# A change to a kernel

A Trainium2 kernel in raw Bass. Each change is traced through the code before it is run; then its result is given, and at the end why.

## The inputs

The reference program's inputs, by name, type and shape:

~~~text
x: float32 [8, 256, 256]
ctx_1024: float32 [8, 120, 256]
L0_attn_Wq: float32 [256, 1024]
L0_attn_Wk: float32 [256, 1024]
L0_attn_Wv: float32 [256, 1024]
L0_attn_Wo: float32 [1024, 256]
L0_attn_bo: float32 [256]
L0_xattn_Wq: float32 [256, 256]
L0_xattn_Wk: float32 [256, 256]
L0_xattn_Wv: float32 [256, 256]
L0_xattn_gru_wih: float32 [768, 256]
L0_xattn_gru_whh: float32 [768, 256]
L0_xattn_gru_bih: float32 [768]
L0_xattn_gru_bhh: float32 [768]
L0_xattn_slot_norm_w: float32 [256]
L0_xattn_input_norm_w: float32 [256]
L0_ffn_gate_w: float32 [256, 8]
L0_ffn_gate_b: float32 [8]
L0_ffn_sh_w1: float32 [256, 1024]
L0_ffn_sh_b1: float32 [1024]
L0_ffn_sh_w2: float32 [1024, 256]
L0_ffn_sh_b2: float32 [256]
L0_ffn_ew1: float32 [8, 256, 1024]
L0_ffn_eb1: float32 [8, 1024]
L0_ffn_ew2: float32 [8, 1024, 256]
L0_ffn_eb2: float32 [8, 256]
~~~

## The kernel

This version passes the check below. Parts that the changes do not touch are left out, as marked.

~~~python
import itertools
from contextlib import ExitStack
import concourse.bass as bass
from concourse import mybir
F32 = mybir.dt.float32
F16 = mybir.dt.float16
BF16 = mybir.dt.bfloat16
U32 = mybir.dt.uint32
I32 = mybir.dt.int32
ALU = mybir.AluOpType
ACT = mybir.ActivationFunctionType
AX = mybir.AxisListType.X
P = 128
WS = 64.0
# ... lines 15 to 26 left out
def decoder_layer(nc, a, out):
    PE, SC, VE, PO, SY = nc.tensor, nc.scalar, nc.vector, nc.gpsimd, nc.sync
    NB, S, D = a["x"].shape
    M = a["ctx_1024"].shape[1]
    INNER = a["L0_attn_Wq"].shape[1]
    HD = 64
    E, _, I = a["L0_ffn_ew1"].shape
    T = NB * S
    NT, DC, IC = T // P, D // P, I // P
    PAIRS = INNER // P
    ITEMS = NB * PAIRS
    DOUBLES = PAIRS // 2
    STAGES = NB * DOUBLES
    G3 = 3 * D
    GT = 512
    NG = T // GT
# ... lines 43 to 50 left out
    with top:
        def sb(ctx, name, shape, dt=F32):
            return ctx.enter_context(nc.sbuf_tensor(name, shape, dt))
        def sem(name):
            return top.enter_context(nc.semaphore(name))
        STAGED = 3
        ps = top.enter_context(nc.psum_tensor("ps", [P, 8, 512], F32))
# ... lines 58 to 128 left out
        def context_loads():
# ... lines 130 to 141 left out
            for n, (dst, src) in enumerate(loads):
                SY.dma_start(dst, src, allow_slow_non_contiguous=n >= 6).then_inc(xw_in, 16)
# ... lines 144 to 150 left out
        wst = [sb(held, f"wst{i}", [P, DC * INNER]) for i in range(4)]
        wqkv = [sb(held, f"wqkv{i}", [P, DC, 3, INNER], F16) for i in range(2)]
        wihT = part(wst[0], 0, DC * G3).rearrange("p (c n) -> p c n", c=DC)
        sqc = part(wst[1], 0, D)
        wb = part(wst[2], 0, DC * G3).rearrange("p (c n) -> p c n", c=DC)
        wa = part(wst[2], 4 * DC * G3, DC * D).rearrange("p (c n) -> p c n", c=DC)
        pnT = part(wst[3], 0, DC * NB * M).rearrange("p (c n) -> p c n", c=DC)
        wbh = [part(wst[0], 2 * DC * G3 * i, DC * G3, F16).rearrange("p (c n) -> p c n", c=DC) for i in range(2)]
        pnh = [part(wst[1], 2 * DC * NB * M * i, DC * NB * M, F16).rearrange("p (c n) -> p c n", c=DC) for i in range(2)]
        vw = [w[:, :, :, :].rearrange("p c k n -> p (c k n)").rearrange("p (b n) -> p b n", b=NB) for w in wqkv]
# ... lines 161 to 167 left out
        def prep_tensor(n):
# ... lines 169 to 171 left out
            elif n <= KEYS:
# ... lines 173 to 180 left out
            elif n < CONTEXTS:
# ... lines 182 to 187 left out
            elif n < FOLDS:
# ... lines 189 to 195 left out
            elif n < KEYS:
# ... lines 197 to 213 left out
        def prep_vector(n):
            bank = ps[:, 6, :]
            VE.wait_ge(xw_mm, n + 1)
            if n < TURNS:
# ... lines 218 to 220 left out
                src = bank if s < 2 else bank.rearrange("p (c n) -> p c n", c=DC)
                if k == 0:
                    if s == 0:
                        VE.wait_ge(w_lo, 13)
                    VE.tensor_copy(cols(wihT), src).then_inc(xw_out, 1)
                else:
                    VE.tensor_scalar(cols(whh[0]), src, WS, None, ALU.mult).then_inc(xw_hi, 1)
                    VE.wait_ge(xw_hi, s + 1)
                    VE.scalar_tensor_tensor(cols(whh[1]), src, WS, cols(whh[0]), ALU.mult,
                                            ALU.subtract).then_inc(xw_out, 1)
            elif n < CONTEXTS:
# ... lines 232 to 234 left out
            elif n < FOLDS:
# ... lines 236 to 248 left out
        def context_biases():
# ... lines 250 to 254 left out
            VE.tensor_scalar(snw[:, :], nw[:, 1, :], XSCALE * WS, None, ALU.mult).then_inc(bias_done, 1)
            VE.wait_ge(bias_done, 4)
        def context_squares(b):
            if b == 0:
                SC.wait_ge(xw_in, 16 * NLOAD)
                SC.wait_ge(w_lo, 13)
# ... lines 261 to 272 left out
        FOLDED = [(wb, wbh, r, slice(0, G3), WS) for r in range(DC)] + [
            (pnT, pnh, r, slice(k * half, (k + 1) * half), 1.0) for k in range(2) for r in range(DC)]
        FOLDED_AT = {26: (0,), 27: (1,), 28: (2,), 29: (3, 4), 30: (5,)}
        def folded_high(q):
            src, parts, r, cols, scale = FOLDED[q]
            if q == 0:
                PO.wait_ge(xw_out, FOLDS)
            PO.tensor_scalar(parts[0][:, r, cols], src[:, r, cols], scale, None, ALU.mult).then_inc(c_made, 1)
        def folded_low(q):
            src, parts, r, cols, scale = FOLDED[q]
            VE.wait_ge(c_made, 1 + q + 1)
            VE.scalar_tensor_tensor(parts[1][:, r, cols], src[:, r, cols], scale, parts[0][:, r, cols], ALU.mult,
# ... lines 285 to 287 left out
        def vw_tensor(i):
            b, k = i // 2, i % 2
            before = [q for q in range(i) if vw_bank(q) == vw_bank(i)]
            if before:
                PE.wait_ge(vw_lo, before[-1] + 1)
            elif i == 0:
                PE.wait_ge(h_out, SHARES_MADE - KEYS)
                PE.wait_ge(xw_out, KEYS + len(FOLDED))
            elif i == 1:
                PE.wait_ge(qk_out, ITEMS)
            elif i < 4:
                PE.wait_ge(pT_out, 2 * STAGES)
            else:
                PE.wait_ge(o_hi, STAGES)
                PE.wait_ge(o_lo, STAGES)
# ... lines 303 to 314 left out
        sh = [[part(wst[2 + g], 2 * DC * GT * i, DC * GT, F16).rearrange("p (c n) -> p c n", c=DC) for i in range(2)]
              for g in range(2)]
        sq = part(wst[2], 4 * DC * GT, DC * GT).rearrange("p (c n) -> p c n", c=DC)
        sqs = part(wst[3], 4 * DC * GT, GT)
# ... lines 319 to 392 left out
        w_in, x_in = loaded[0:4], loaded[4:7]
        with ExitStack() as c:
            wo = [sb(c, f"wo{i}", [P, PAIRS, D], F16) for i in range(2)]
# ... lines 396 to 398 left out
            v_sb = [sb(c, f"v{i}", [P, S // P, 2, P]) for i in range(2)]
            prob = [sb(c, f"prob{i}", [P, 4, 384]) for i in range(2)]
            pT = sb(c, "pT", [P, 4, 384])
            oT = [sb(c, f"oT{i}", [P, PAIRS, S], F16) for i in range(2)]
            nmx, den, rden = ([sb(c, f"{k}{u}", [P, 4, 2]) for u in range(2)] for k in ("nmx", "den", "rden"))
            bst = sb(c, "bst", [P, 2, 6])
            mv = sb(c, "mv", [P, 2, 2])
            ve = sb(c, "ve", [P, 2])
            rstd = sb(c, "rstd", [P, 2])
            warm = sb(c, "warm", [P, 1])
            piece = [sb(c, f"piece{u}", [P, I]) for u in range(STAGED)]
            parted = [sb(c, f"parted{u}", [P, 2 * I], F16) for u in range(STAGED)]
# ... lines 411 to 417 stand in the diff
            qk_out, v_out, masked, exped = (sem(k) for k in ("qk_out", "v_out", "masked", "exped"))
            recip, normed, pT_out, o_hi, o_lo = (
                sem(k) for k in ("recip", "normed", "pT_out", "o_hi", "o_lo"))
            y_added, y_stat, y_rstd, y_out = (sem(k) for k in ("y_added", "y_stat", "y_rstd", "y_out"))
            nc.all_engine_barrier()
            FIRST, LAST = -2, STAGES
            WARM = 16
# ... lines 425 to 434 stand in the diff
                return t[:, :, COLS[h]]
            def query_tile(t):
                return slice(0, P) if t == 0 else slice(P, 3 * P)
            def batch_ending(j):
                return j // DOUBLES - 1 if j >= DOUBLES and j % DOUBLES == 0 else None
            def batch_turned(j):
                return j // DOUBLES + X_EARLY if j % DOUBLES == 1 and j // DOUBLES + X_EARLY < NB else None
            def input_bank(b):
                return 7 if b == 0 else 6
            SHARES_FROM = 8
            def share_at(j):
                n = j - SHARES_FROM
# ... lines 447 to 452 left out
            low_shares, high_at, made = {}, {}, 0
            for j in range(LOW_FROM, STAGES):
                for place, n in enumerate(room(j)):
                    n = min(n, LOW_SHARES * PIECES - made)
                    low_shares[j, place] = range(made, made + n)
                    for q in range(PIECES):
                        if made <= LOW_SHARES * q < made + n:
                            high_at.setdefault(j - 1, []).append(q)
# ... lines 461 to 468 left out
            def piece_place(q):
                src = piece_source(q)
                return piece[q % STAGED][:, :].rearrange("p (k n) -> p k n", k=src.shape[1])
# ... lines 472 to 477 left out
            def piece_high(q):
                SC.wait_ge(p_in[q % STAGED], 16 * (q // STAGED + 1))
                if q >= STAGED:
                    SC.wait_ge(p_out[q % STAGED], 16 * (q // STAGED))
                SC.mul(piece_part(q, 0), like_part(q), WS).then_inc(p_hi, 1)
            def piece_low(n):
# ... lines 484 to 490 left out
                VE.scalar_tensor_tensor(share(piece_part(q, 1)), share(like_part(q)), WS, share(piece_part(q, 0)), ALU.mult,
# ... lines 492 to 499 left out
            def attention_sync():
                xv = a["x"].rearrange("b (t p) d -> p (b t) d", p=P)
                wv = {k: a[f"L0_attn_W{k}"].rearrange("(c p) n -> p c n", p=P) for k in "qkv"}
                into = [w[:, :].rearrange("p (c n) -> p c n", c=DC) for w in wst]
                SY.dma_start(xs[:, 0:2, :], xv[:, 0:2, :]).then_inc(x_in[0], 16)
                SY.dma_start(into[WK][:, :, COLS[0]], wv["k"][:, :, COLS[0]]).then_inc(w_in[WK], 16)
                SY.dma_start(xs[:, 2:4, :], xv[:, 2:4, :]).then_inc(x_in[1], 16)
                for h, landed in ((1, w_more), (2, w_rest)):
                    for n, k in ((WQ, "q"), (WK, "k"), (WV, "v")):
                        SY.dma_start(into[n][:, :, COLS[h]], wv[k][:, :, COLS[h]]).then_inc(landed, 16)
                SY.dma_start(wst[WO][:, :].rearrange("p (s n) -> p s n", s=PAIRS),
                             a["L0_attn_Wo"].rearrange("(s p) n -> p s n", p=P)).then_inc(w_in[WO], 16)
# ... lines 512 to 518 left out
                SY.dma_start(rows_x[0:P, :], zrow[:, :]).then_inc(zeroed, 16)
                SY.dma_start(back_y[0:P, :], zrow[:, 0:D]).then_inc(zeroed, 16)
                for q in range(PIECES + STAGED - 1):
                    if PIECES_EARLY <= q < PIECES:
                        piece_load(q)
                    if q >= STAGED - 1:
                        piece_store(q - STAGED + 1)
                for q in range(PIECES - STAGED, PIECES):
                    SY.wait_ge(p_out[q % STAGED], 16 * (q // STAGED + 1))
            def attention_loads():
                wv = {k: a[f"L0_attn_W{k}"].rearrange("(c p) n -> p c n", p=P) for k in "qkv"}
                into = [w[:, :].rearrange("p (c n) -> p c n", c=DC) for w in wst]
                SC.dma_start(into[WQ][:, :, COLS[0]], wv["q"][:, :, COLS[0]]).then_inc(w_in[WQ], 16)
# ... lines 532 to 537 stand in the diff
                    PO.wait_ge(recip, 2 * m + p + 1)
                    for h in (2 * p, 2 * p + 1):
                        for t in range(2):
                            r = query_tile(t)
                            PO.tensor_scalar(prob[u][:, h, r], prob[u][:, h, r], rden[u][:, h, t:t + 1],
                                             1.0, ALU.mult, ALU.mult).then_inc(normed, 1)
                def add_bias(b):
                    PO.wait_ge(x_turned, b + 1)
                    PO.wait_ge(bo_in, 16)
                    rows = xs[:, 2 * b:2 * b + 2, :]
                    PO.tensor_tensor(rows, rows, bo[:, :].unsqueeze(1).broadcast_to((P, 2, D)),
                                     ALU.add).then_inc(bo_added, 1)
# ... lines 550 to 555 stand in the diff
                    if 0 <= j + 1 < STAGES:
                        normalise(j + 1, 0)
                        normalise(j + 1, 1)
                    if batch_ending(j) is not None and j < LAST:
                        root(batch_ending(j))
                    if j == 8:
                        context_root()
                    for q in FOLDED_AT.get(j, ()):
                        folded_high(q)
                square_sums(0)
                root(NB - 1)
                slot_root(0)
                PO.wait_ge(zeroed, 32)
            def attention_tensor():
# ... lines 570 to 580 left out
                def turn_prob(m):
                    for p in range(2):
                        if m + 1 < STAGES:
                            PE.wait_ge(masked, 8 * (m + 1) + 4 * (p + 1))
# ... lines 585 to 590 left out
                def project_qk(n):
                    b, cols = n // PAIRS, slice(n % PAIRS * P, n % PAIRS * P + P)
                    if n >= 1:
                        PE.wait_ge(qk_out, n)
                    if n % PAIRS == 0:
                        PE.wait_ge(x_hi, b + 1)
                        PE.wait_ge(x_lo, b + 1)
                    for k in range(2):
                        if n == 0:
                            PE.wait_ge(w_lo, k + 1)
                        if n == 2:
                            PE.wait_ge(w_lo, k + 4)
                        if n == PAIRS // 2:
                            PE.wait_ge(w_lo, k + 7)
                        w = [[wqkv[h][:, ch, k, cols] for h in range(2)] for ch in range(DC)]
                        x = [[batch_xT(h, b)[:, ch, :] for h in range(2)] for ch in range(DC)]
                        mm = split_matmuls(PE, ps[:, 0, k * S:(k + 1) * S], list(zip(w, x)))
                    mm.then_inc(qk_mm, 1)
                def scores(m):
                    if m >= 2:
                        PE.wait_ge(pT_out, 2 * (m - 1))
                    for p in range(2):
                        PE.wait_ge(qk_out, 2 * m + p + 1)
                        for t in range(2):
                            for h in range(2):
                                r = slice(HD * h, HD * h + HD)
                                mm = PE.matmul(ps[:, 2 + 2 * p + h, query_tile(t)], qk[p][r, 0, t * P:t * P + P],
                                               qk[p][r, 1, 0:(t + 1) * P], start=True, stop=True)
                        mm.then_inc(s_mm, 1)
                def weigh_values(m):
                    PE.wait_ge(pT_out, 2 * (m + 1))
                    PE.wait_ge(v_out, min(m + 2, STAGES))
                    for p in range(2):
                        for t, key, at in ((0, 0, 0), (1, 0, P), (1, 1, 2 * P)):
                            for h in range(2):
                                r = slice(HD * h, HD * h + HD)
                                mm = PE.matmul(ps[r, 1, (2 * p + t) * P:(2 * p + t) * P + P], v_sb[m % 2][:, key, p, r],
# ... lines 628 to 630 left out
                def project_v(m):
                    b, at = m // DOUBLES, m % DOUBLES * 2 * P
                    if m == 0:
                        PE.wait_ge(w_lo, 3)
# ... lines 635 to 637 left out
                    elif m == 1:
                        PE.wait_ge(v_out, 1)
                    if m == 1:
                        PE.wait_ge(w_lo, 6)
                    if m == DOUBLES // 2:
                        PE.wait_ge(w_lo, 9)
                    for t in range(S // P):
                        x = [[batch_xT(h, b)[:, ch, t * P:t * P + P] for h in range(2)] for ch in range(DC)]
                        w = [[wqkv[h][:, ch, 2, at:at + 2 * P] for h in range(2)] for ch in range(DC)]
                        mm = split_matmuls(PE, ps[:, 1, t * 2 * P:(t + 1) * 2 * P], list(zip(x, w)))
                    mm.then_inc(v_mm, 1)
                def output_projection(m):
# ... lines 650 to 652 left out
                    if b == 0:
                        PE.wait_ge(w_lo, 10 + slot // 2)
# ... lines 655 to 657 left out
                    elif b >= 1 and slot == 0:
                        PE.wait_ge(y_added, b)
                    for t in range(2):
                        o = [[oT[h][:, s, t * P:t * P + P] for h in range(2)] for s in (slot, slot + 1)]
                        w = [[wo[h][:, s, :] for h in range(2)] for s in (slot, slot + 1)]
                        mm = split_matmuls(PE, ps[:, 7, t * D:t * D + D], list(zip(o, w)), first=slot == 0 and t == 0,
                                           last=slot == PAIRS - 2, skip_group_check=True)
# ... lines 665 to 671 left out
                for j in range(FIRST, LAST + 1):
                    if 0 <= j + 1 < STAGES:
                        scores(j + 1)
                    if 0 <= j - 1 < STAGES:
# ... lines 676 to 678 left out
                        if j == STAGES - 1:
                            prep_tensor(share_at(j))
                        weigh_values(j - 1)
                    if j + 2 < STAGES:
                        project_qk(2 * (j + 2))
                    if share_at(j) is not None and j < STAGES - 1:
# ... lines 685 to 691 left out
                    if 0 <= j < STAGES:
                        turn_prob(j)
                    if 0 <= j - 1 < STAGES:
                        output_projection(j - 1)
                    if j + 2 < STAGES:
                        project_qk(2 * (j + 2) + 1)
                    if j == FIRST:
                        turn_inputs(1)
                    if batch_turned(j) is not None:
                        PE.wait_ge(x_hi, batch_turned(j))
                        PE.wait_ge(x_lo, batch_turned(j))
                        turn_inputs(batch_turned(j))
                    if 0 <= j + 1 < STAGES:
                        project_v(j + 1)
                squares(0)
                vw_tensor(4)
                vw_tensor(5)
                vw_tensor(6)
            def attention_scalar():
                def inputs_high(b):
                    SC.wait_ge(x_turned, b + 1)
# ... lines 713 to 730 stand in the diff
                            SC.activation(at, at, ACT.Exp, bias=nmx[u][:, h, t:t + 1], scale=-1.0,
                                          accum_out=den[u][:, h, t:t + 1]).then_inc(exped, 1)
                def queries_keys(n):
                    SC.wait_ge(qk_mm, n + 1)
                    if n >= 2:
                        SC.wait_ge(s_mm, n - 1)
                    SC.mul(qk[n % 2][:, :, :], ps[:, 0, :].rearrange("p (k t) -> p k t", k=2), 1 / WS).then_inc(qk_out, 1)
                def probs_turned(m):
                    SC.wait_ge(p_turned, 2 * m + 2)
                    if m >= 1:
                        SC.wait_ge(o_mm, m)
                    SC.copy(pT[:, 2:4, :], ps[:, 4:6, 0:384]).then_inc(pT_out, 1)
                def values_out(m):
                    SC.wait_ge(v_mm, m + 1)
                    if m >= 2:
                        SC.wait_ge(o_mm, m - 1)
                    SC.mul(v_sb[m % 2][:, :, :, :], ps[:, 1, :].rearrange("p (t m n) -> p t m n", t=2, m=2),
                           1 / WS).then_inc(v_out, 1)
                def heads_high(m):
                    slot, b = 2 * (m % DOUBLES), m // DOUBLES
                    SC.wait_ge(o_mm, m + 1)
                    if b >= 1:
# ... lines 753 to 775 stand in the diff
                        probs_turned(j)
                    if SHARES <= j < 2 * SHARES:
                        context_squares(2 * (j - SHARES))
# ... lines 779 to 795 stand in the diff
                high_part(1)
                vw_high(2)
                vw_high(3)
                squared_slots(1)
                vw_high(4)
            def attention_vector():
                def inputs_low(b):
                    VE.wait_ge(x_hi, b + 1)
                    bank = input_bank(b)
                    VE.tensor_tensor(batch_xT(1, b),
                                     ps[:, bank, :].rearrange("p (c t) -> p c t", c=DC),
# ... lines 807 to 813 stand in the diff
                                            ALU.mult, ALU.subtract).then_inc(w_lo, 1)
                def masks(m, p):
                    u = m % 2
                    VE.wait_ge(s_mm, 2 * m + p + 1)
                    if p == 0 and m >= 2:
                        VE.wait_ge(p_turned, 2 * (m - 1))
                    for h in (2 * p, 2 * p + 1):
                        for t in range(2):
                            r = query_tile(t)
                            VE.tensor_tensor_reduce(prob[u][:, h, r], ps[:, 2 + h, r], mask[:, r], -SCALE, HIGHEST,
                                                    ALU.add, ALU.min, nmx[u][:, h, t:t + 1]).then_inc(masked, 1)
                def reciprocals(m, p):
# ... lines 826 to 833 left out
                def heads_low(m):
                    slot = 2 * (m % DOUBLES)
                    hi, lo = (oT[i][:, slot:slot + 2, :].rearrange("p s q -> p (s q)") for i in range(2))
                    VE.wait_ge(o_hi, m + 1)
                    VE.tensor_tensor(lo, ps[:, 1, :], hi, ALU.subtract).then_inc(o_lo, 1)
                def add_projection(b):
                    rows = xs[:, 2 * b:2 * b + 2, :]
                    VE.wait_ge(bo_added, b + 1)
                    VE.wait_ge(y_mm, SHARES * (b + 1))
                    VE.scalar_tensor_tensor(rows, ps[:, 7, :].rearrange("p (t n) -> p t n", n=D), 1 / WS, rows, ALU.mult,
# ... lines 844 to 862 left out
                weight_low(0)
                weight_low(1)
                weight_low(2)
                VE.wait_ge(const_cut, 3)
                for j in range(FIRST, LAST + 1):
                    if 0 <= j + 1 < STAGES:
                        masks(j + 1, 0)
                        masks(j + 1, 1)
                    if j == LAST:
                        vw_low(0)
                        vw_low(1)
                    for n in low_shares.get((j, 0), ()):
# ... lines 875 to 880 stand in the diff
                        probs_turned(j)
                    if 0 <= j + 1 < STAGES:
                        reciprocals(j + 1, 1)
                    if batch_ending(j - 1) is not None and j - 1 < LAST:
                        first_norm(batch_ending(j - 1))
                    share = share_at(j)
                    if share is not None and share < KEYS:
                        prep_vector(share)
                    for q in FOLDED_AT.get(j - 1, ()):
                        folded_low(q)
                    for i in LOW_AT.get(j, ()):
                        weight_low(i)
                    for n in low_shares.get((j, 1), ()):
                        piece_low(n)
                    for n in low_shares.get((j, 2), ()):
# ... lines 896 to 903 left out
                    if j == FIRST:
                        inputs_low(1)
                    if batch_turned(j) is not None:
                        inputs_low(batch_turned(j))
                    if batch_ending(j) is not None and j < LAST:
# ... lines 909 to 932 left out
        tri, earlier, lg = (mask[:, k * P:(k + 1) * P] for k in range(3))
# ... lines 934 to 937 left out
        def norm_back(g):
            PE.wait_ge(s_out, 2 * (STEPS - NG + g + 1))
            if g >= 2:
                PE.wait_ge(gate_out, g - 1)
            for t in range(TG):
                for ch in range(DC):
                    at = (t % 2) * D + ch * P
                    tr = PE.transpose(ps[:, norm_pair(g) + t // 2, at:at + P], slots[:, g, ch, t * P:t * P + P],
                                      ident[:, :])
            tr.then_inc(n_back, 1)
# ... lines 948 to 974 left out
        def norm_forth(g):
            PE.wait_ge(n_norm, TG * (g + 1))
            for ch in range(DC):
                for t in range(TG):
                    tr = PE.transpose(ps[:, norm_pair(g) + ch, t * P:t * P + P], xs[:, g * TG + t, ch * P:ch * P + P],
                                      ident[:, :])
            tr.then_inc(n_forth, 1)
# ... lines 982 to 988 left out
        def gate_cuts():
            VE.wait_ge(gate_in, 32)
            VE.tensor_scalar(gwh[0][:, :, :], gw[:, :, :], WS, None, ALU.mult).then_inc(gate_cut, 1)
            VE.wait_ge(gate_cut, 1)
            VE.scalar_tensor_tensor(gwh[1][:, :, :], gw[:, :, :], WS, gwh[0][:, :, :], ALU.mult,
                                    ALU.subtract).then_inc(gate_cut, 1)
        def norm_gate(g):
            PE.wait_ge(gate_cut, 2)
            PE.wait_ge(n_lo, g + 1)
            PE.wait_ge(n_hi, g + 1)
            for t in range(TG):
                x = [[xT[:, g, i, ch, t * P:t * P + P] for i in range(2)] for ch in range(DC)]
                w = [[gwh[i][:, ch, :] for i in range(2)] for ch in range(DC)]
                mm = split_matmuls(PE, ps[:, norm_pair(g), t * E:t * E + E], list(zip(x, w)))
            mm.then_inc(gate_mm, 1)
        def norm_logits(g):
            VE.wait_ge(gate_mm, g + 1)
            VE.scalar_tensor_tensor(lg[:, g * TG:(g + 1) * TG, :],
                                    ps[:, norm_pair(g), 0:TG * E].rearrange("p (t e) -> p t e", e=E), 1 / WS,
# ... lines 1008 to 1033 left out
        with ExitStack() as c:
# ... lines 1035 to 1062 left out
            def slots_tensor():
# ... lines 1064 to 1157 left out
                for n in range(STEPS):
                    gates_r(n, 0)
                    if n == STEPS - 1:
                        norm_forth(0)
                    if n == STEPS - 2:
                        PE.wait_ge(rr_out, STEPS)
                        PE.wait_ge(sc_out, BG * STEPS)
                        norm_back(0)
                    gates_z(n, 0)
                    if n == STEPS - 1:
                        PE.wait_ge(c_eps2, STEPS)
                        PE.wait_ge(an_out, BG * STEPS)
                        norm_back(1)
# ... lines 1171 to 1173 left out
                    if n == STEPS - 1:
                        norm_gate(0)
# ... lines 1176 to 1188 left out
            def slots_scalar():
                def sums_high(n):
# ... lines 1191 to 1193 left out
                    SC.mul(sqh[0][:, :], sqs[:, :], SQ_UP).then_inc(h_sq, 1)
# ... lines 1195 to 1199 left out
                def exponentials(n):
                    SC.wait_ge(g_neg, n + 1)
                    if n >= 1:
                        SC.wait_ge(an_out, BG * n)
                    for k in range(BG):
                        SC.activation(ex[0:M, k, :], sc[0:M, k, :], ACT.Exp, bias=gneg[0:M, k:k + 1],
                                      accum_out=gden[0:M, k:k + 1]).then_inc(g_exp, 1)
# ... lines 1207 to 1211 left out
                def gate_r(n, ch):
# ... lines 1213 to 1216 left out
                    SC.activation(tr_[:, :], ps[:, 0, :], ACT.Tanh, bias=b_tz[:, ch:ch + 1],
                                  scale=0.5 / WS).then_inc(tr_out, 1)
                def gate_z(n, ch):
# ... lines 1220 to 1223 left out
                    SC.activation(tz[:, :], ps[:, 1, :], ACT.Tanh, bias=b_tz[:, DC + ch:DC + ch + 1],
                                  scale=0.5 / WS).then_inc(tz_out, 1)
                def hidden_n(n, ch):
# ... lines 1227 to 1230 left out
                    SC.activation(hn[:, :], ps[:, 2, :], ACT.Identity, bias=bhh[:, 2 * DC + ch:2 * DC + ch + 1],
                                  scale=0.5 / WS).then_inc(hn_out, 1)
# ... lines 1233 to 1236 left out
                exponentials(0)
# ... lines 1238 to 1247 left out
                exponentials(1)
                sums_high(2)
                for n in range(STEPS):
# ... lines 1251 to 1267 left out
                    if n + 2 < STEPS:
                        exponentials(n + 2)
# ... lines 1270 to 1324 left out
            def slots_vector():
# ... lines 1326 to 1331 left out
                def scaled_scores(n):
# ... lines 1333 to 1336 left out
                    for k in range(BG):
                        VE.tensor_tensor_reduce(sc[0:M, k, :], ps[0:M, 5, k * S:(k + 1) * S],
                                                rr[0:M, k * S:(k + 1) * S], 1 / WS, LOWEST, ALU.mult, ALU.max,
# ... lines 1340 to 1369 left out
                def candidate(n, ch):
# ... lines 1371 to 1375 left out
                    VE.scalar_tensor_tensor(t2[:, :], ps[:, 3, :], 1 / WS, t1[:, :], ALU.mult,
# ... lines 1377 to 1453 left out
        with ExitStack() as c:
# ... lines 1455 to 1498 left out
            behind, places, turn_at = route(1), route(P), route(NT)
# ... lines 1500 to 1527 left out
            MS = NG * IC
            MF = MS - IC
# ... lines 1530 to 1559 left out
            def rows_turned(engine, i):
                engine.wait_ge(turned_in[i % TURNED], 16 * (i // TURNED + 1))
            BASES = (0, 1, NG - 1, 2)
            def store_base(g):
                SY.wait_ge(O_sum, BASES.index(g) + 1)
# ... lines 1565 to 1597 left out
            def number_constants():
# ... lines 1599 to 1606 left out
                for to, src in ((turn_at, turns), (places, pos), (numbers[:, 0, :], tok), (behind, far)):
                    PO.tensor_copy(to, src).then_inc(made, 1)
                PO.wait_ge(made, 16)
                PO.tensor_scalar(numbers[:, 1, :], numbers[:, 0, :], -1.0, None, ALU.mult).then_inc(made, 1)
            def ffn_pool():
                def hidden_low(m):
                    PO.wait_ge(H_hi, m + 1)
                    if m == 3:
                        PO.wait_ge(s_out, 2 * STEPS)
                    if m >= 3:
                        PO.wait_ge(O_mm, m - 2)
                    PO.tensor_tensor(hh[m % 3][1], hf[m % 2], hh[m % 3][0], ALU.subtract).then_inc(H_low, 1)
                for m in range(MF):
                    hidden_low(m)
                    if m == 0:
# ... lines 1622 to 1628 stand in the diff
                    if m in GATHER_AT:
                        PO.wait_ge(r_line, NAMED)
                        PO.wait_ge(x_stored, 16 * (STORED + 1))
                        gather(GATHER_AT.index(m))
            LOADED = 16
            first_experts = []
            READ_AT = (MF - 2, MF - 1)
            def experts_from(engine, i):
                _, values = nc.values_load_multi_w_load_instructions(
                    tile_e[0:1, i:min(i + LOADED, NTILE)], engines=(engine,), min_val=0, max_val=E - 1,
                    skip_runtime_bounds_check_because="a count of at least zero, cut at E - 1 where it is made",
                    bass_reorder=False)
                return list(values)
            def late_bank(m):
                return m % IC % 2 + (6 if m >= MF else 0)
            def low_made(m):
                return (H_low, m + 1) if m < MF else (H_late, m + 1 - MF)
            def up(m):
# ... lines 1647 to 1654 left out
                if m == MF:
                    PE.wait_ge(r_line, NAMED)
                if m == MF + 1:
# ... lines 1658 to 1673 left out
            def down(m):
# ... lines 1675 to 1684 left out
                if m == MF:
# ... lines 1686 to 1689 left out
            def ffn_tensor():
                def counts():
# ... lines 1692 to 1694 left out
                    PE.matmul(ps[:, 6, 0:P], tri, both_te, start=True, stop=False)
                    PE.matmul(ps[:, 7, 0:1], both_te, ones[:, 0:1], start=True, stop=True).then_inc(count_mm, 1)
                def before():
                    PE.wait_ge(count_out, 1)
                    PE.matmul(ps[:, 6, 0:P], cnt[:, 0:1].broadcast_to((P, P)), earlier, start=False, stop=True)
                    PE.matmul(ps[:, 7, E:2 * E], cnt[:, 0:1].broadcast_to((P, P)), same_e[:, :], start=True,
                              stop=True).then_inc(count_mm, 1)
                def rows_of(n):
                    PE.wait_ge(r_line, PARTED + 3 * (n + 1))
                    for t in range(HALF):
                        mm = PE.matmul(ps[:, 6, 0:NTILE], at_pos[n % 2][:, t, :], at_tile[n % 2][:, t, :],
                                       start=n == 0 and t == 0, stop=n == 3 and t == HALF - 1)
# ... lines 1707 to 1715 stand in the diff
                        up(m)
                    for work in beside.get(m, ()):
                        work()
                    if m >= 2:
                        down(m - 2)
                    for work in behind.get(m, ()):
                        work()
                    if m == 3:
                        norm_forth(1)
                    if m in READ_AT:
                        PE.wait_ge(r_line, TILES_KNOWN)
                        first_experts.extend(experts_from(mybir.EngineType.PE, LOADED * READ_AT.index(m)))
            def hidden(m):
# ... lines 1729 to 1731 left out
                SC.activation(hf[m % 2], ps[:, late_bank(m), :], ACT.Gelu_apprx_tanh, bias=b1s[:, m % IC:m % IC + 1],
                              scale=1 / WS).then_inc(H_gelu, 1)
# ... lines 1734 to 1737 left out
            def ffn_scalar():
                SC.wait_ge(b_in, 48)
                for m in range(MF):
                    if m in (0, 2):
                        SC.wait_ge(n_back, 2 + m // 2)
                    hidden(m)
                    if m == 1:
                        new(STEPS - 1, 1)
                    if m in (2, 4):
                        token_high(m // 2 - 1)
                    if m == 3:
                        norm_high(1)
# ... lines 1750 to 1756 stand in the diff
                    if m == 11:
                        SC.wait_ge(r_line, 2)
                        SC.activation(pe_, lg, ACT.Exp).then_inc(r_exp, 1)
                        SC.wait_ge(r_line, 7)
                        SC.activation(p2, m2, ACT.Exp).then_inc(r_exp, 1)
            def bc(t, n=E):
                return t.unsqueeze(2).broadcast_to((P, t.shape[1], n))
            BOTH = 12
            PARTED = 34
            def choose_experts():
                favour = iota_r[:, :].unsqueeze(1).broadcast_to((P, NT, E))
                VE.wait_ge(gate_out, NG)
# ... lines 1769 to 1861 left out
            def name_rows():
# ... lines 1863 to 1866 left out
                VE.tensor_scalar(empty, named, 0.0, behind[:, 0:1], ALU.is_equal, ALU.mult).then_inc(r_line, 1)
# ... lines 1868 to 1884 left out
            def shared_out(g):
                VE.wait_ge(b_in, 48)
                VE.wait_ge(O_mm, (g + 1) * IC)
                VE.scalar_tensor_tensor(
                    shared[g], ps[:, down_bank(g):down_bank(g) + 2, :].rearrange("p b (t d) -> p (b t) d", d=D),
                    1 / WS, b2s[:, :].unsqueeze(1).broadcast_to((P, TG, D)), ALU.mult, ALU.add).then_inc(O_out, 1)
# ... lines 1891 to 1902 left out
            def ffn_vector():
                for m in range(MF):
# ... lines 1905 to 1931 left out
                    if m in PART_AT:
                        part_choices(PART_AT.index(m))
# ... lines 1934 to 1949 left out
            def experts_pool():
# ... lines 1951 to 1960 left out
                PO.tensor_scalar(ident_up, ident[:, :], WS, None, ALU.mult).then_inc(made, 1)
                for i in range(2, NTILE + 6):
                    if i < NTILE:
                        if i == 2:
                            PO.wait_ge(H_low, MF - 1)
# ... lines 1966 to 1978 left out
            def experts_tensor():
# ... lines 1980 to 1992 left out
                def tile_pair(up, e_up, down, e_down):
                    if up is not None:
                        rows_turned(PE, up)
                    if down is not None:
# ... lines 1997 to 2000 left out
                    if up == 0:
                        PE.wait_ge(H_gelu, MF)
# ... lines 2003 to 2006 left out
                    for k in range(IC):
                        if up is not None and up >= 2 and k % 4 == 0:
                            PE.wait_ge(U_bias, 2 * (up - 2) + k // 4 + 1)
                        ups = up_chunk(up, e_up, k) if up is not None else iter(())
                        downs = down_chunk(down, e_down, k) if down is not None else iter(())
# ... lines 2012 to 2016 left out
                        if up is not None and k % 4 == 3:
                            last_up.then_inc(U_mm, 1)
                    if down is not None:
# ... lines 2020 to 2027 left out
                def last_downs():
                    for n in range(2):
                        for m in range(MS - 3, MS):
# ... lines 2031 to 2040 left out
                for i in range(NTILE):
# ... lines 2042 to 2045 left out
                    else:
                        up(MF + i - (NTILE - 2))
                        tile_pair(None, None, i, expert[i])
                for m in range(MF + 2, MS):
                    up(m)
                    if m - 2 < MS - 3:
# ... lines 2052 to 2054 left out
            def experts_scalar():
# ... lines 2056 to 2072 left out
                for i in range(NTILE):
# ... lines 2074 to 2077 left out
                    else:
                        hidden(MF + i - (NTILE - 2))
                weigh(NTILE - 1)
                for m in range(MF + 2, MS):
                    hidden(m)
            def experts_vector():
# ... lines 2084 to 2090 left out
                def biased(i, e):
                    u = i % 2
                    for q in range(2):
# ... lines 2094 to 2098 left out
                        VE.scalar_tensor_tensor(z, ps[:, 2 * u + q, :].rearrange("p (k t) -> p k t", k=4), 1 / WS,
# ... lines 2100 to 2104 left out
                def back(i, e):
# ... lines 2106 to 2112 left out
                    VE.scalar_tensor_tensor(yo[u][:, :], ps[:, 4 + u, D:2 * D], 1 / WS, b2e[:, bass.ds(e, 1), :].squeeze(1),
                                            ALU.mult, ALU.add).then_inc(D_out, 1)
                    VE.wait_ge(D_out, 2 * i + 1)
                    VE.scalar_tensor_tensor(yo[u][:, :], ps[:, 4 + u, 0:D], 1 / WS, yo[u][:, :], ALU.mult,
# ... lines 2117 to 2128 left out
                for i in range(NTILE):
# ... lines 2130 to 2138 left out
                    else:
                        late_low(MF + i - (NTILE - 2))
            def late_low(m):
                VE.wait_ge(H_hi, m + 1)
                VE.wait_ge(O_mm, m - 2)
                VE.tensor_tensor(hh[m % 3][1], hf[m % 2], hh[m % 3][0], ALU.subtract).then_inc(H_late, 1)
            def combine_loaded(engine, q):
                engine.wait_ge(loaded[q], 32 if q < len(w_in) + len(x_in) else 16)
            def combine_load(engine, q):
                rows = back_y[P + q * CT * P:P + (q + 1) * CT * P, :].rearrange("(t p) d -> p t d", p=P)
                engine.dma_start(xs[:, q * CT:(q + 1) * CT, :], rows).then_inc(loaded[q], 16)
# ... lines 2150 to 2160 left out
                    SY.dma_start(ov[:, q * CT:(q + 1) * CT, :], xs[:, q * CT:(q + 1) * CT, :]).then_inc(stored, 16)
                SY.wait_ge(stored, 16 * CHUNKS)
            def sums(t):
                late = t - EARLY
                return xs[:, t, :] if late < 0 else ps[:, down_bank(NG - 1) + late // 2, late % 2 * D:late % 2 * D + D]
            FOURS = EARLY // TG
            FOUR_ROOTED = 4
            def combine_vector():
                def statistics(tiles, done):
                    for t in tiles:
                        if t < EARLY and t % CT == 0:
                            combine_loaded(VE, t // CT)
                        VE.bn_stats(st3[:, t, :], sums(t)).then_inc(f_stat, 1)
# ... lines 2174 to 2185 stand in the diff
                    done = 2 * EARLY + (2 * CT + 1) * n
                    statistics(range(first, first + CT), done)
                    VE.wait_ge(f_stat, done + 2 * CT)
                    VE.tensor_scalar(ve3[:, first:first + CT], mv3[:, first:first + CT, 1], LN_EPS * WS * WS, None,
                                     ALU.add).then_inc(f_stat, 1)
                for n in range(TG // CT):
                    VE.wait_ge(f_rstd, FOUR_ROOTED * FOURS + n + 1)
                    for t in range(EARLY + CT * n, EARLY + CT * n + CT):
                        VE.tensor_scalar(xs[:, t, :], sums(t), mv3[:, t, 0:1], rs3[:, t:t + 1], ALU.subtract,
                                         ALU.mult).then_inc(f_late, 1)
            def combine_pool():
                for q in range(FOURS):
# ... lines 2198 to 2244 left out
~~~

## The check

Each version is built for the chip and then run in the instruction-level simulator with its race detector on. The run must end, and the outputs must be finite and agree with the reference within bounds. A version can fail by a data race, a semaphore race, a deadlock, NaN or inf, wrong values, a read of memory that it has not written, or a refusal by the build. The simulator fills memory that was never written with NaN and refuses most reads of bytes that still belong to an earlier tile. The race detector takes semaphore waits and drains, with what follows from them, as order. Queue order serves between TensorE's matmuls and transposes, except in the row-tile case below; on another engine it does not order a compute instruction's write after an earlier compute instruction's read, whatever the distance. It also counts as data races, when nothing orders them, two engines on one PSUM bank and 32-partition quadrant, reads included; two matmuls from different row tiles of one tiling mode into one bank and quadrant; and two Pool instructions in which different Q7 cores both read or both write the same 16 partitions, the cores being counted from each operand's start partition. A wait on an engine's compute instruction covers its earlier compute instructions. Most reads of SBUF or PSUM bytes last written under another tensor's name are refused, padding included.

## Change 1, to the kernel above

~~~diff
--- before.py
+++ after.py
@@ -411,7 +411,7 @@
             bo_in = sem("bo_in")
             p_in = [sem(f"p_in{u}") for u in range(STAGED)]
             p_hi, p_lo = sem("p_hi"), sem("p_lo")
-            w_more, w_rest, w_hi, w_lo, bo_added = sem("w_more"), sem("w_rest"), sem("w_hi"), sem("w_lo"), sem("bo_added")
+            w_more, w_hi_pool, w_rest, w_hi, w_lo, bo_added = sem("w_more"), sem("w_hi_pool"), sem("w_rest"), sem("w_hi"), sem("w_lo"), sem("bo_added")
             x_turned, x_hi, x_lo = sem("x_turned"), sem("x_hi"), sem("x_lo")
             qk_mm, v_mm, s_mm, p_turned, o_mm, y_mm = (
                 sem(k) for k in ("qk_mm", "v_mm", "s_mm", "p_turned", "o_mm", "y_mm"))
@@ -425,10 +425,11 @@
             X_EARLY = 2
             SHARES = PAIRS // 2
             WQ, WK, WV, WO = range(4)
+            HIGH_BY_POOL = (6, 7)
             COLS = (slice(0, 2 * P), slice(2 * P, 4 * P), slice(4 * P, INNER))
             CUTS = tuple((n, h) for h in range(3) for n in (WQ, WK, WV)) + tuple((WO, h) for h in range(4))
-            HIGH_AT = {-2: (3, 4), -1: (6, 7), 0: (8, 9), 1: (10,), 2: (11,), 3: (12,)}
-            LOW_AT = {-2: (3, 4), -1: (5, 6, 7), 0: (8, 9), 1: (10,), 2: (11,), 3: (12,)}
+            HIGH_AT = {-2: (3, 4), 0: (8, 9), 1: (10,), 2: (11,), 3: (12,)}
+            LOW_AT = {-2: (3, 4), 0: (8, 9), 1: (10,), 2: (11,), 3: (12,)}
             def weight_part(t, n, h):
                 if n == WO:
                     return t[:, 2 * h:2 * h + 2, :]
@@ -532,6 +533,18 @@
                 SC.dma_start(into[WV][:, :, COLS[0]], wv["v"][:, :, COLS[0]]).then_inc(w_in[WV], 16)
                 SC.wait_ge(const_fill, 4)
                 SC.activation(warm[:, :], powh[:, 0:1], ACT.Exp)
+            def weight_high(engine, i):
+                n, h = CUTS[i]
+                if n == WO or h == 0:
+                    engine.wait_ge(w_in[n], 16)
+                else:
+                    engine.wait_ge(w_more if h == 1 else w_rest, 48)
+                hi = weight_part(wqkv[0][:, :, n, :] if n < 3 else wo[0][:, :, :], n, h)
+                src = weight_part(wst[n][:, :].rearrange("p (c n) -> p c n", c=DC if n < 3 else PAIRS), n, h)
+                if engine is PO:
+                    PO.tensor_scalar(hi, src, WS, None, ALU.mult).then_inc(w_hi_pool, 1)
+                else:
+                    SC.mul(hi, src, WS).then_inc(w_hi, 1)
             def attention_pool():
                 def normalise(m, p):
                     u = m % 2
@@ -550,6 +563,8 @@
                 def root(b):
                     PO.wait_ge(y_stat, 5 * (b + 1))
                     PO.tensor_tensor(rstd[:, :], ve[:, :], powh[:, 0:2], ALU.pow).then_inc(y_rstd, 1)
+                for i in HIGH_BY_POOL:
+                    weight_high(PO, i)
                 for j in range(FIRST, LAST + 1):
                     if j >= 0 and j % DOUBLES == 0 and j // DOUBLES < NB:
                         add_bias(j // DOUBLES)
@@ -713,18 +728,9 @@
                     bank = input_bank(b)
                     SC.copy(batch_xT(0, b),
                             ps[:, bank, :].rearrange("p (c t) -> p c t", c=DC)).then_inc(x_hi, 1)
-                def weight_high(i):
-                    n, h = CUTS[i]
-                    if n == WO or h == 0:
-                        SC.wait_ge(w_in[n], 16)
-                    else:
-                        SC.wait_ge(w_more if h == 1 else w_rest, 48)
-                    hi = wqkv[0][:, :, n, :] if n < 3 else wo[0][:, :, :]
-                    src = wst[n][:, :].rearrange("p (c n) -> p c n", c=DC if n < 3 else PAIRS)
-                    SC.mul(weight_part(hi, n, h), weight_part(src, n, h), WS).then_inc(w_hi, 1)
-                def exponentials(m, p):
+                def exponentials(m, heads):
                     u = m % 2
-                    for h in (2 * p, 2 * p + 1):
+                    for h in heads:
                         SC.wait_ge(masked, 8 * m + 2 * (h + 1))
                         for t in range(2):
                             at = prob[u][:, h, query_tile(t)]
@@ -753,23 +759,31 @@
                         SC.wait_ge(y_mm, (b - 1) * SHARES + slot // 2 + 1)
                     SC.copy(oT[0][:, slot:slot + 2, :].rearrange("p s q -> p (s q)"), ps[:, 1, :]).then_inc(o_hi, 1)
                 inputs_high(0)
-                weight_high(0)
-                weight_high(1)
-                weight_high(2)
+                weight_high(SC, 0)
+                weight_high(SC, 1)
+                weight_high(SC, 2)
                 for j in range(FIRST, LAST + 1):
                     if 0 <= j < STAGES:
                         values_out(j)
-                    if 0 <= j + 1 < STAGES:
-                        exponentials(j + 1, 0)
+                    for q in high_at.get(j - 1, ()):
+                        piece_high(q)
+                    if j + 1 == 0:
+                        exponentials(0, (0,))
+                        queries_keys(2)
+                        exponentials(0, (1, 2))
+                        queries_keys(3)
+                        exponentials(0, (3,))
+                    elif 0 < j + 1 < STAGES:
+                        exponentials(j + 1, (0, 1))
                     if j == LAST:
                         vw_high(0)
                         vw_high(1)
                     if 0 <= j - 1 < STAGES:
                         heads_high(j - 1)
-                    if j <= 0:
+                    if j in (FIRST, 0):
                         queries_keys(2 * (j + 2))
-                    if 0 <= j + 1 < STAGES:
-                        exponentials(j + 1, 1)
+                    if 0 < j + 1 < STAGES:
+                        exponentials(j + 1, (2, 3))
                     if 0 < j < STAGES - 2:
                         queries_keys(2 * (j + 2))
                     if 0 <= j < STAGES:
@@ -779,17 +793,15 @@
                         context_squares(2 * (j - SHARES) + 1)
                     if share_at(j) is not None and share_at(j) >= KEYS:
                         prep_scalar(share_at(j), 6)
-                    if j + 2 < STAGES:
+                    for i in HIGH_AT.get(j, ()):
+                        weight_high(SC, i)
+                    if j + 2 < STAGES and j != -1:
                         queries_keys(2 * (j + 2) + 1)
-                    for i in HIGH_AT.get(j, ()):
-                        weight_high(i)
-                    for q in high_at.get(j, ()):
-                        piece_high(q)
                     if j == LAST - 1:
                         high_part(0)
                     if j == FIRST:
                         inputs_high(1)
-                        weight_high(5)
+                        weight_high(SC, 5)
                     if batch_turned(j) is not None:
                         inputs_high(batch_turned(j))
                 squared_slots(0)
@@ -807,7 +819,10 @@
                                      batch_xT(0, b), ALU.subtract).then_inc(x_lo, 1)
                 def weight_low(i):
                     n, h = CUTS[i]
-                    VE.wait_ge(w_hi, i + 1)
+                    if i in HIGH_BY_POOL:
+                        VE.wait_ge(w_hi_pool, HIGH_BY_POOL.index(i) + 1)
+                    else:
+                        VE.wait_ge(w_hi, i + 1 - sum(k < i for k in HIGH_BY_POOL))
                     hi, lo = ((w[:, :, n, :] for w in wqkv) if n < 3 else (w[:, :, :] for w in wo))
                     src = wst[n][:, :].rearrange("p (c n) -> p c n", c=DC if n < 3 else PAIRS)
                     VE.scalar_tensor_tensor(weight_part(lo, n, h), weight_part(src, n, h), WS, weight_part(hi, n, h),
@@ -875,6 +890,10 @@
                         piece_low(n)
                     if 0 <= j + 1 < STAGES:
                         reciprocals(j + 1, 0)
+                    if j == -1:
+                        weight_low(5)
+                        weight_low(6)
+                        weight_low(7)
                     if 0 <= j - 1 < STAGES:
                         heads_low(j - 1)
                     if 0 <= j < STAGES:
@@ -1622,7 +1641,7 @@
                         difference(STEPS - 1, 1)
                     if m == 3:
                         norm_root(2)
-                    if m == 5:
+                    if m == 6:
                         norm_root(3)
                     if m == 11:
                         number_constants()
@@ -1707,9 +1726,9 @@
                     mm.then_inc(hot_mm, 1)
                 both_te = both.rearrange("p t e -> p (t e)")
                 beside = {1: [lambda: norm_back(2)],
-                          8: [lambda: norm_gate(2), lambda: norm_forth(3)],
-                          10: [lambda: norm_gate(3)]}
-                behind = {5: [lambda: norm_gate(1)], 6: [lambda: norm_back(3), lambda: norm_forth(2)], 12: [counts], 13: [before],
+                          8: [lambda: norm_gate(2)]}
+                behind = {5: [lambda: norm_gate(1)], 6: [lambda: norm_back(3), lambda: norm_forth(2)],
+                          9: [lambda: norm_forth(3)], 10: [lambda: norm_gate(3)], 12: [counts], 13: [before],
                           16: [lambda: rows_of(0)], 17: [lambda: rows_of(1)], 18: [lambda: rows_of(2)], 19: [lambda: rows_of(3)]}
                 for m in range(MF + 2):
                     if m < MF:
@@ -1750,7 +1769,7 @@
                     if m == 6:
                         norm_high(2)
                         token_high(2)
-                    if m == 8:
+                    if m == 9:
                         norm_high(3)
                         token_high(3)
                         token_high(4)
@@ -2174,12 +2193,12 @@
                     VE.wait_ge(f_stat, done + len(tiles))
                     for t in tiles:
                         VE.bn_aggr(mv3[:, t, :], st3[:, t, :]).then_inc(f_stat, 1)
-                for m in range(MF + 2, MS - 1):
+                for m in range(MF + 2, MS - 2):
                     late_low(m)
                 for q in range(FOURS):
                     statistics(range(TG * q, TG * q + TG), 2 * TG * q)
-                    if q == 0:
-                        late_low(MS - 1)
+                    if q < 2:
+                        late_low(MS - 2 + q)
                 for n in range(TG // CT):
                     first = EARLY + CT * n
                     VE.wait_ge(O_mm, MS - 2 + n)
~~~

### Trace

1. Hunks in order.
 - Semaphores: `w_hi_pool` is added.
 - Tables: `HIGH_BY_POOL = (6, 7)`; stage -1 leaves `HIGH_AT` and `LOW_AT`.
 - `weight_high(engine, i)` is hoisted, with a Pool branch writing `wqkv[0]` from `wst`.
 - `attention_pool`: cuts 6 and 7 are made before the loop.
 - `attention_scalar`: `exponentials` takes a heads list. `piece_high` moves from the end of stage j-1 to stage j after `values_out`. Stage -1 interleaves `queries_keys(2)` and `(3)`. `HIGH_AT` work goes ahead of the odd `queries_keys`.
 - `weight_low`: new wait arithmetic. `attention_vector`: lows 5, 6, 7 come after `reciprocals(0, 0)`.
 - FFN: Pool `norm_root(3)` goes from m 5 to 6. PE `norm_forth(3)` goes from beside 8 to behind 9, and `norm_gate(3)` from beside 10 to behind 10. SC `norm_high(3)` and its tokens go from 8 to 9.
 - Combine: `late_low(MS - 2)` comes after the first four statistics, `late_low(MS - 1)` after the second four.

2. Do the `w_hi` counts still match? CUTS: 0-2 are Q, K, V of COLS[0]; 3-5 of COLS[1]; 6-8 of COLS[2]; 9-12 are WO. The Scalar order is 0, 1, 2, then stage -2 gives 3, 4 and `weight_high(SC, 5)`, stage 0 gives 8, 9, then 10, 11, 12. Values after each: 1..6, then 7 for cut 8, 8 for cut 9, 11 for cut 12. `w_hi, i + 1 - sum(k < i ...)`: i=5 gives 6, i=8 gives 7, i=12 gives 11. They agree. Pool: cut 6 makes `w_hi_pool` 1, cut 7 makes it 2; `index(i) + 1` asks 1 and 2. Each semaphore has one incrementing engine.

3. `w_lo` order on Vector: 0, 1, 2; stage -2: 3, 4; stage -1: 5, 6, 7; stage 0: 8, 9. Counts 7 and 8 belong to cuts 6 and 7, which `PE.wait_ge(w_lo, k + 7)` expects. `project_v(1)` asks 6, cut 5; `DOUBLES // 2` asks 9, cut 8. All hold.

4. Is the Pool write ordered with its neighbours? It reads `wst[0]` and `wst[1]` after `w_rest` 48, which is all three DMAs on that semaphore. Vector reads the high half after `w_hi_pool`. PE reads it after `w_lo`, which Vector increments after that wait. The later overwrites of `wst[0]` (`VE.wait_ge(w_lo, 13)`) and `wst[1]` (`SC.wait_ge(w_lo, 13)`) stand behind count 8, hence behind the Pool reads. The two Pool writes touch different columns, and both operands start at partition 0, so each core keeps to its own partitions.

5. Is the Pool instruction legal? It has an SBUF fp32 source, an SBUF fp16 destination, and the immediate WS. It touches no PSUM, which the Trainium skill's PSUM page forbids to GpSimd. The form equals that of `folded_high`. `engine is PO` compares the very variable passed in. `weight_part` on `[P, DC, INNER]` gives matching 3-D shapes.

6. Can Pool block at its new wait? It stands first in `attention_pool`. The `w_rest` DMAs are issued by Sync with no wait printed before them, so it is released.

7. Stage -1 on Scalar. `exponentials(0, (0,))` needs `masked` 2, from scores(0). `queries_keys(2)` needs `qk_mm` 3 and `s_mm` 1. `project_qk(2)` needs `qk_out` 2 and `w_lo` 4 and 5, all from stage -2. Heads 1, 2 need `masked` 4 and 6. `queries_keys(3)` needs `qk_mm` 4; PE's `project_qk(3)` needs `qk_out` 3, just given. No PE item before it needs an exponential of head 3. Could Vector hold this up? Vector runs both `masks(0, ...)` before `reciprocals(0, 0)`, so `masked` reaches 8 first. The cycle does not form. The overwrites of `qk[0]` and `qk[1]` wait for `s_mm` 1 and 2, the two score groups that read them.

8. Are any `queries_keys` lost or doubled? Even: 0 at -2, 2 at -1, 4 at stage 0, then `0 < j < STAGES - 2`. Odd: 1 at -2, 3 inside the interleave with `j != -1` skipping the old place, 5 at stage 0. Exponentials for stage m ≥ 1 run as (0, 1) and (2, 3). The order of `exped` increments is head by head as before.

9. HIGH_AT ahead of the odd `queries_keys`: cuts 3, 4 wait `w_more`, cut 9 waits `w_in[WO]`, both DMA only. Nothing there depends on `qk_out`.

10. Vector at stage -1: cut 5 needs `w_hi` 6, made in stage -2. Cuts 6, 7 need Pool's preamble. Neither depends on `reciprocals(0, 1)`.

11. `piece_high` moved later: `high_at` key j-1 is set for a first low share in stage j, up to key STAGES-2, so it runs by j = STAGES-1. Nothing is dropped. Vector's low at place 0 of stage j follows `masks(j+1)`, which needs `qk_out` and `pT_out` from Scalar's stage j-1; the high stands before `exponentials(j+1)`. Could the high wait for a piece q-3 whose low finishes in place 1 or 2 of stage j, behind `exped`? Its wait on `p_out` would then stall Scalar ahead of those exponentials. The old high stood even earlier in the same queue and carried the same wait, so such a layout would have stalled the passing version too. A low of q-3 at place 0 needs nothing of Scalar's stage j. It is free.

12. FFN. Pool `hidden_low(6)` needs `H_hi` 7 and `O_mm` 4 (down(3), PE m=5); PE issues up(6) before behind[6]. Then `norm_root(3)` needs the statistics after `norm_back(3)`, in behind[6]. PE m=7 needs `H_low` 6 and m=8 needs `H_low` 7, both made before the root. SC at 9 runs `norm_high(3)` after `hidden(9)`; PE's up(9) precedes behind[9] with `norm_forth(3)`, which waits `n_norm`. `norm_gate(3)` behind 10 waits `n_lo` and `n_hi` 4; SC's norm work at 9 needs nothing of PE m=10. SC's router wait at m=11 follows `gate_out` 4, and `counts` sits at 12. PSUM pair order is still carried by `n_norm`, `n_hi`, `n_lo` and `gate_out`. The Vector places for group 3 are left out (lines 1905 to 1931); the printed waits show no cycle through them.

13. Combine. `late_low` order is unchanged, so `(H_late, m + 1 - MF)` holds. Does it require FOURS ≥ 2? xs has NT tiles and sums beyond EARLY live in one group's banks, so EARLY is NT - TG; with NG = 4 FOURS is 3, and both calls happen. `late_low(MS-1)` waits `O_mm` MS-3, met by down(MS-4) in PE's loop, before `last_downs`. That down needs the low of MS-4, made before any statistics. The new dependence is that `last_downs` now waits behind loads for tiles 4 to 7. Those loads carry groups other than the last, whose sums stay in PSUM, so no late down feeds them by the printed lines. The load waits are at 2150 to 2160, left out. `f_stat` counts are untouched by `late_low`.

14. Weighing: no fault found. The riskiest new access is Pool's write of `wqkv[0]` cuts 6 and 7, closed by `VE.wait_ge(w_hi_pool, HIGH_BY_POOL.index(i) + 1)` and PE's `w_lo` 7 and 8. A residual risk is an unprinted wait on `w_hi` 12 or 13, or the unprinted waits of the combine loads, either giving a deadlock. The forecast is a pass.

Verdict before the run: it passes the check (chance of passing: 86 in 100).

### Result

The version failed with a data race.

~~~text
PsumBankConflict: PSUM bank conflict (core 0): PE WRITE(ps) and the earlier DVE READ(ps) both use PSUM bank 3, partitions 0-31, and nothing orders them: the earlier instruction is DVE instruction #15 and engine PE is only synchronized with DVE instructions through #12.
Prior Instruction I-1320 : DVE TENSOR_TENSOR_REDUCE_ADD_MIN out=[dt.float32@prob0_set+512:[[1536, 128], [1, 256]], dt.float32@nmx0_set+3:[[8, 128], [1, 1]]] in=[dt.float32@ps_set+1664:[[4096, 128], [1, 256]], dt.float32@mask_set+128:[[384, 128], [1, 256]], 300000000000000000000000000000000000000, -0.125] isa_opcode=174 verify=True op_name=TENSOR_TENSOR_REDUCE_ADD_MIN rd1_en=True subdim=0 shape=CustomDveShape.TTSS imm2=0.0 row=1 perf_max=0 stateful=False 
Current Instruction I-2507 :  PE Matmult out=[dt.float32@ps_set+1536:[[4096, 128], [1, 128]]] in=[dt.float32@slots_set+265472:[[4096, 64], [1, 128]], dt.float32@slots_set+265216:[[4096, 64], [1, 128]]] start_tensor_calc=True stop_tensor_calc=True tile_size=(64, 128) tile_position=(64, 0) 
~~~

## Trying a fix

PE's write is `scores(1)`, p 0, h 1, t 0: offset 1536 is bank 3, column 0. DVE #15 is `masks(0, 0)`, h 1, t 1: `prob0`, offset 1664. PE's cover ends at #12. `scores(1)` waits only for `qk_out` 3; its `pT_out` wait starts at m = 2. Formerly `queries_keys(2)` followed both heads of `exponentials(0, 0)`, hence `masked` 4. The new `exponentials(0, (0,))` ahead of it carries only `masked` 2. The same slip is at p 1: `queries_keys(3)` now precedes head 3, so `qk_out` 4 carries `masked` 6 while bank 5 needs 8. Step 7 checked the `qk` buffers, not these banks. A direct wait in `scores(1)` for `masked` 4 and 8 mends both pairs and keeps the interleave. Later groups follow `turn_prob`'s `masked` waits.

~~~diff
--- before.py
+++ after.py
@@ -627,4 +627,6 @@
                     for p in range(2):
                         PE.wait_ge(qk_out, 2 * m + p + 1)
+                        if m == 1:
+                            PE.wait_ge(masked, 4 * (p + 1))
                         for t in range(2):
                             for h in range(2):
~~~

Each head gives two `masked` increments, so 4 covers banks 2 and 3, and 8 covers banks 4 and 5. Vector runs both `masks(0, ...)` at the start of stage -1, fed by `scores(0)`, which PE issues before `scores(1)`; no cycle forms. The increments come from one engine in order. The remaining risk is a later fault, in the moved FFN or combine work, that this early stop hid; that weighs moderately. Chance of passing: 83 in 100.

The patched version passed the check.

The run bears out both missing orders being closed without a deadlock or a fault behind them; the patched version was not run on a chip. The p 1 wait, for bank 5, was never tested alone. The patch cures the fault. Its only excess is that the first matmul into bank 2, and the first into bank 4, now wait for the reads of the bank beside them as well. It gives up only the overlap of `scores(1)` with reads of the banks it overwrites; Scalar's interleave stays.

## Why change 1 failed

The Trainium skill's PSUM page and the check agree: two engines on one bank and quadrant must be ordered. Before the change, Scalar's `masked` waits ahead of `queries_keys(2)` and `queries_keys(3)` supplied that order through `qk_out`; `turn_prob(0)` comes too late for `scores(1)`. By that page a chip raises `PSUM_COLLISION`, with mostly wrong reads, where the two accesses meet in time; and the t=1 matmul could overwrite unread scores. A chip could be harmed.

The trace in hindsight. Step 7 went wrong. It ran the new interleave for deadlock and for the overwrite of `qk[0]` and `qk[1]`, then stopped. It never asked what `qk_out` 3 and 4 release on PE besides `project_qk`. Its remark that `masked` "reaches 8 first" spoke of Vector's own program order; nothing made PE wait for that value before `scores(1)`.

The printed lines sufficed. `SC.wait_ge(masked, 8 * m + 2 * (h + 1))` gives 2, 4, 6, 8 for the four heads, and the diff shows which of them each `queries_keys` call now precedes.

Step 14 therefore ranked Pool's write as the riskiest access, when the one that failed was a PE write that the diff does not touch. Step 8 counted the calls correctly, but a count says nothing of the waits that had stood ahead of each call.

To carry over. When an increment is moved ahead of waits on its own queue, list every consumer of that semaphore and recount which earlier reads and writes it still implies, in SBUF by bytes and in PSUM by bank and quadrant. Look first at early trips where a guard such as `if m >= 2` leaves no other wait.
